# A change to a kernel

A Trainium2 kernel in raw Bass. Each change is traced through the code before it is run; then its result is given, and at the end why.

## The inputs

From the reference program:

~~~python
kernel_name = 'mk_conv_preact_d2_conv_nhwc512_r2_5e03ec'
_drawn_inputs = setup_inputs
def setup_inputs(seed: int=0):
    np.random.seed(seed)
    _w = jnp.asarray
    def _rec_inputs():
        import jax
        import jax.numpy as jnp
        _gk = jax.random.key(seed)
        x = -0.0003929 + 0.9999 * jax.random.normal(jax.random.fold_in(_gk, 1), (8, 32, 32, 256), jnp.float32)
        return x
    x = _rec_inputs()
    def _L0_conv_setup():
        import jax, jax.numpy as jnp
        import numpy as np
        DIM = 256
        NUM_HEADS = 8
        B, NW, W = (8, 32, 32)
        key = jax.random.key(seed)
        k1, k2, k3 = jax.random.split(key, 3)
        x = jax.random.normal(k1, (B, NW, W, DIM), dtype=jnp.float32)
        w_qkv = jax.random.normal(k2, (DIM, 3 * DIM), dtype=jnp.float32) * DIM ** (-0.5)
        w_proj = jax.random.normal(k3, (DIM, DIM), dtype=jnp.float32) * DIM ** (-0.5)
        b_proj = jnp.zeros((DIM,), dtype=jnp.float32)
        return {'x': x, 'w_qkv': w_qkv, 'w_proj': w_proj, 'b_proj': b_proj}
    _L0_conv_all = _L0_conv_setup()
    _L0_conv_in = {k: v for k, v in _L0_conv_all.items() if k in ('w_qkv', 'w_proj', 'b_proj')}
    del _L0_conv_all
    def _L1_conv_setup():
        import jax, jax.numpy as jnp
        import numpy as np
        key = jax.random.key(seed)
        k1, k2, k3, k4, k5 = jax.random.split(key, 5)
        B, H, W, C = (4, 32, 32, 256)
        ratio = 8
        d = C // ratio
        x = jax.random.normal(k1, (B, H, W, C), dtype=jnp.float32)
        Wq = jax.random.normal(k2, (C, d), dtype=jnp.float32) * np.sqrt(2.0 / C)
        Wk = jax.random.normal(k3, (C, d), dtype=jnp.float32) * np.sqrt(2.0 / C)
        Wv = jax.random.normal(k4, (C, C), dtype=jnp.float32) * np.sqrt(2.0 / C)
        gamma = jax.random.normal(k5, (1,), dtype=jnp.float32)
        return {'x': x, 'Wq': Wq, 'Wk': Wk, 'Wv': Wv, 'gamma': gamma}
    _L1_conv_all = _L1_conv_setup()
    _L1_conv_in = {k: v for k, v in _L1_conv_all.items() if k in ('Wq', 'Wk', 'Wv', 'gamma')}
    del _L1_conv_all
    return {'x': x, 'L0_conv_w_qkv': _L0_conv_in['w_qkv'], 'L0_conv_w_proj': _L0_conv_in['w_proj'], 'L0_conv_b_proj': _L0_conv_in['b_proj'], 'L1_conv_Wq': _L1_conv_in['Wq'], 'L1_conv_Wk': _L1_conv_in['Wk'], 'L1_conv_Wv': _L1_conv_in['Wv'], 'L1_conv_gamma': _L1_conv_in['gamma']}
def setup_inputs(seed=0):
    import zlib
    import numpy as np
    out = dict(_drawn_inputs(seed))
    spreads = {'L0_conv_b_proj': (0.0, 0.1)}
    factors = {}
    for name, (base, spread) in spreads.items():
        noise = np.random.default_rng([zlib.crc32(name.encode()), seed]).standard_normal(out[name].shape)
        drawn = base * np.exp(spread * noise) if base else spread * noise
        out[name] = jnp.asarray(drawn.astype(out[name].dtype))
    for name, factor in factors.items():
        out[name] = (out[name] * factor).astype(out[name].dtype)
    return out
~~~

## The kernel

This version passes the check below. Parts that the changes do not touch are left out, as marked.

~~~python
import concourse.bass as bass
from concourse import mybir
from contextlib import ExitStack
F32 = mybir.dt.float32
F16 = mybir.dt.float16
ALU = mybir.AluOpType
ACT = mybir.ActivationFunctionType
X = mybir.AxisListType.X
P = 128
IMAGES, TOKENS, CH = 8, 1024, 256
TILES = TOKENS // P
CT = CH // P
CHUNK = 512
CHUNKS = TOKENS // CHUNK
TPC = CHUNK // P
HEADS, DH = 8, 32
WIN = 32
GROUP = 8
DVE_HIGH = (1, 3, 4)
VCOL = CH + 2
EPS = 1e-5
ROW_SCALE = 2.0 ** 15
def nth(b, per, n):
    return b * per + n
def build(nc, x, w_qkv, w_proj, b_proj, wq1, wk1, wv1, gamma, ident_d, group_d, masks_d, out):
    x_v = x.rearrange("b (t y) w c -> b t (y w) c", t=TILES)
    out_v = out.rearrange("b (t y) w c -> b t (y w) c", t=TILES)
    with ExitStack() as ctx:
        def sb(name, shape, dt=F32):
            return ctx.enter_context(nc.sbuf_tensor(name, shape, dt))
        def sem(name):
            return ctx.enter_context(nc.semaphore(name))
# ... lines 33 to 92 left out
        pa = ctx.enter_context(nc.psum_tensor("pa", [P, 4, CHUNK], F32))
        pb = ctx.enter_context(nc.psum_tensor("pb", [P, 4, CHUNK], F32))
# ... lines 95 to 123 left out
        a_oh = sem("a_oh")
        a_ol = sem("a_ol")
        a_ox = sem("a_ox")
        b_copy = sem("b_copy")
        b_qk = sem("b_qk")
        b_qkh = sem("b_qkh")
        b_qkl = sem("b_qkl")
        b_stack = sem("b_stack")
        b_v = sem("b_v")
        b_vh = sem("b_vh")
        b_vl = sem("b_vl")
        b_s = sem("b_s")
        b_max = sem("b_max")
# ... lines 137 to 146 left out
        b_yfac = sem("b_yfac")
        b_y = sem("b_y")
        b_out = [sem(f"b_out{j}") for j in range(4)]
        n_ = {k: {e: sem(f"{k}n_{e}") for e in (
# ... lines 151 to 161 left out
            "r",
            "nb",
            "xn",
            "nh",
            "nl",
        )} for k in "ab"}
        bufs = {"a": dict(src=xin, xT=a_xT, xn=xn32, nh=a_nh, nl=a_nl, ps=pa, col=384, **norm["a"], **{"s_" + k: v for k, v in n_["a"].items()}),
                "b": dict(src=x1, xT=b_xT, xn=xn32, nh=b_nh, nl=b_nl, ps=pb, col=0, **norm["b"], **{"s_" + k: v for k, v in n_["b"].items()})}
        def after(eng, s, value):
            if not (isinstance(value, int) and value <= 0):
                eng.wait_ge(s, value)
        def all_steps(eng, first, second):
            def peeled(half, i):
                half(i, *(0 <= n < IMAGES for n in (i, i - 1, i + 1, i + 2)))
            for i in range(-1, 2):
                peeled(first, i)
                peeled(second, i)
            with eng.Fori(2, IMAGES - 3) as i:
                first(i, True, True, True, True)
                second(i, True, True, True, True)
            for i in range(IMAGES - 3, IMAGES + 1):
                peeled(first, i)
                peeled(second, i)
        def split3(out_ap, lhs, rhs, start=True, stop=True):
            (lh, ll), (rh, rl) = lhs, rhs
            nc.tensor.matmul(out_ap, lh, rh, start=start, stop=False)
            nc.tensor.matmul(out_ap, lh, rl, start=False, stop=False)
            return nc.tensor.matmul(out_ap, ll, rh, start=False, stop=stop)
        def last_image(b):
            return isinstance(b, int) and b == IMAGES - 1
        def result_bank(b, it):
            if last_image(b):
                it = it % 6
                return pa[:, it, :] if it < 4 else pb[:, it - 2, :]
            return pb[:, 2 + it % 2, :]
        def out_banks(g):
            return pa[:].rearrange("p w (t g su i) -> p g (w t) su i", t=TILES, g=2, i=4)[:, g]
        def out_parts(part, g):
            return o_src[:].rearrange("p s u l g (n i) -> p l g n (s u) i", i=4)[:, part, g]
        def store_pair(eng, b, j):
            dst = out_v[b] if isinstance(b, int) else out_v[bass.ds(b, 1)].rearrange("o t p c -> (o t) p c")
            eng.wait_ge(b_y, nth(b, 8, 2 * j + 2))
            eng.nop(nofuse=True)
            eng.dma_start(dst[2 * j:2 * j + 2].rearrange("t p c -> p t c"), y[:, 2 * j:2 * j + 2, :]).then_inc(b_out[j], 16)
        block = ctx.enter_context(nc.Block())
        @block.sync
        def _(sp):
            sp.dma_start(ident[:], ident_d).then_inc(s_const, 16)
            def load(b):
                for c in range(CHUNKS):
                    after(sp, n_["a"]["tr"], nth(b, 4, 0))
                    sp.nop(nofuse=True)
                    after(sp, a_xb, nth(b, 1, 0))
                    sp.nop(nofuse=True)
                    src = x_v[b] if isinstance(b, int) else x_v[bass.ds(b, 1)].rearrange("o t p c -> (o t) p c")
                    sp.dma_start(xin[:, c * TPC:(c + 1) * TPC, :],
                                 src[c * TPC:(c + 1) * TPC].rearrange("t p c -> p t c")).then_inc(a_load[c], 16)
            def b_stacks(b):
                sp.wait_ge(b_qkl, nth(b, 2, 2))
                sp.nop(nofuse=True)
                after(sp, b_st, nth(b, 8, 0))
                sp.nop(nofuse=True)
                sp.dma_start(q_stack[0:64, :], qk_hl[0:64, :]).then_inc(b_stack, 16)
                sp.dma_start(k_stack[32:96, :], qk_hl[64:128, :]).then_inc(b_stack, 16)
                sp.dma_start(q_stack[64:96, :], qk_hl[0:32, :]).then_inc(b_stack, 16)
                sp.dma_start(k_stack[0:32, :], qk_hl[64:96, :]).then_inc(b_stack, 16)
            def a_regroup(b):
                sp.wait_ge(a_ol, nth(b, 2, 2))
                sp.nop(nofuse=True)
                after(sp, a_y, nth(b, 4, 0))
                sp.nop(nofuse=True)
                for r in range(4):
                    for s in range(4):
                        sp.dma_start(o_dst[32 * s:32 * s + 32, r], o_src[32 * r:32 * r + 32, s]).then_inc(a_ox, 16)
            def first(i, b, o, m, f):
                for j in range(3):
                    if o: store_pair(sp, i - 1, j)
            def second(i, b, o, m, f):
                if m: a_regroup(i + 1)
                if f and not (isinstance(i, int) and i + 3 >= IMAGES): load(i + 3)
                if m: b_stacks(i + 1)
            sp.dma_start(wp_f, w_proj.rearrange("(a p) n -> p a n", p=P)).then_inc(s_wp, 16)
            for n, w in enumerate((wq1, wq1, wk1, wk1)):
                sp.dma_start(wqk1_f[:, :, n * 32:(n + 1) * 32], w.rearrange("(a p) n -> p a n", p=P)).then_inc(s_wqk1, 16)
            load(0)
            second(-2, False, False, False, True)
            all_steps(sp, first, second)
            for j in range(4):
                sp.wait_ge(b_out[j], nth(IMAGES, 16, 0))
        @block.tensor
        def _(pe):
            def transposes(k, b, jobs):
                u = bufs[k]
                for j in jobs:
                    c, ct = divmod(j, CT)
                    if k == "a":
                        bank = j
                        pe.wait_ge(a_load[c], nth(b, 16, 16))
                        after(pe, a_sub, nth(b, 2, 0))
                    else:
                        bank = 2 + j % 2
                        pe.wait_ge(a_x1, nth(b, 4, 2 * (c + 1)))
                        if j < 2:
                            after(pe, b_vl, nth(b, 4, j - 1))
                        else:
                            pe.wait_ge(u["s_xt"], nth(b, 4, j - 1))
                    for t in range(TPC):
                        last = nc.tensor.transpose(u["ps"][:, bank, t * P:(t + 1) * P],
                                                   u["src"][:, c * TPC + t, ct * P:(ct + 1) * P], ident[:])
                    last.then_inc(u["s_tr"], 1)
            def group_mean(k, b):
                u = bufs[k]
                pe.wait_ge(u["s_mv"], nth(b, 2, 2))
                if k == "a":
                    after(pe, b_qkl, nth(b, 2, -2))
                nc.tensor.matmul(pb[:, 2, u["col"]:u["col"] + CT], group_avg[:], u["mv"][:, :, 0], start=True, stop=True).then_inc(u["s_gm"], 1)
            def group_var(k, b):
                u = bufs[k]
                pe.wait_ge(u["s_var"], nth(b, 1, 1))
                nc.tensor.matmul(pb[:, 3, u["col"]:u["col"] + CT], group_avg[:], u["e"][:], start=True, stop=True).then_inc(u["s_gv"], 1)
            def project_T(out_ap, wh, wl, cols, c, nh, nl):
                tok = slice(c * CHUNK, (c + 1) * CHUNK)
                for ct in range(CT):
                    last = split3(out_ap, (wh[:, ct, cols], wl[:, ct, cols]), (nh[:, ct, tok], nl[:, ct, tok]),
                                  start=(ct == 0), stop=(ct == CT - 1))
                return last
            def project(out_ap, lhs, wh, wl, cols):
                for ct in range(CT):
                    last = split3(out_ap, (lhs[0][:, ct], lhs[1][:, ct]), (wh[:, ct, cols], wl[:, ct, cols]),
                                  start=(ct == 0), stop=(ct == CT - 1))
                return last
            def a_project_qk(b, c, ds):
                for d in ds:
                    pe.wait_ge(n_["a"]["nl"], nth(b, 4, 2 * c + 2))
                    if c == 0:
                        after(pe, a_ol, nth(b, 2, 0))
                    elif d < 2:
                        pe.wait_ge(a_qe, nth(b, 4, d + 1))
                    elif isinstance(b, int) and b == 0:
                        pe.wait_ge(a_ke, nth(b, 4, d - 1))
                    else:
                        pe.wait_ge(a_x1, nth(b, 4, d - 3))
                    project_T(pa[:, d, :], wqkv_h, wqkv_l, slice(d * P, (d + 1) * P), c, a_nh, a_nl).then_inc(a_qk, 1)
            def a_project_v(b, js):
                for j in js:
                    if j < 2:
                        after(pe, b_exp, nth(b, 8, -8))
                    else:
                        pe.wait_ge(a_ve, nth(b, 4, j - 1))
                    for t in range(2):
                        tok = slice((2 * j + t) * P, (2 * j + t + 1) * P)
                        last = project(pb[:, j % 2, t * CH:(t + 1) * CH], (a_nh[:, :, tok], a_nl[:, :, tok]),
                                       wqkv_h, wqkv_l, slice(2 * CH, 3 * CH))
                    last.then_inc(a_v, 1)
            def a_scores(b, ts):
                if ts[0] == 0:
                    pe.wait_ge(a_qe, nth(b, 4, 4))
                    pe.wait_ge(a_ke, nth(b, 4, 4))
                    pe.nop(nofuse=True)
                if ts[0] == TPC:
                    pe.wait_ge(a_sub, nth(b, 2, 1))
                    pe.nop(nofuse=True)
                for t in ts:
                    for g in range(2):
                        for w in range(4):
                            n = t * 4 + w
                            tok = slice(n * WIN, (n + 1) * WIN)
                            for r in range(4):
                                rows = slice(32 * r, 32 * r + 32)
                                col = (2 * (t % TPC) + g) * WIN
                                last = nc.tensor.matmul(pa[32 * w:32 * w + 32, r, col:col + WIN],
                                                        qkT[rows, g, tok], qkT[rows, 2 + g, tok], start=True, stop=True)
                if ts[-1] % TPC == TPC - 1:
                    last.then_inc(a_s, 1)
            def a_output(b, b_next, ts):
                if ts[0] == 0:
                    pe.wait_ge(a_pt, nth(b, 2, 2))
                    pe.nop(nofuse=True)
                    if b_next:
                        pe.wait_ge(n_["a"]["xt"], nth(b, 4, 8))
                        pe.nop(nofuse=True)
                for t in ts:
                    for g in range(2):
                        for r in range(4):
                            h = 4 * g + r
                            blk = (r * 8 + 2 * (t % TPC) + g) * WIN
                            for w in range(4):
                                rows = slice(32 * w, 32 * w + 32)
                                col = (2 * t + g) * WIN
                                last = nc.tensor.matmul(pa[32 * r:32 * r + 32, w, col:col + WIN], v_tok[rows, t, h * DH:(h + 1) * DH],
                                                        pT[rows, t // TPC, blk:blk + WIN], start=True, stop=True)
                if ts[-1] == TILES - 1:
                    last.then_inc(a_o, 1)
            def a_projection(b, b_next, js):
                for j in js:
                    pe.wait_ge(a_ox, nth(b, 256, 256))
                    if j >= 2:
                        pe.wait_ge(a_x1, nth(b, 4, j - 1))
                    elif b_next:
                        pe.wait_ge(a_ke, nth(b, 4, j + 5))
                    for t in range(2):
                        h = 2 * j + t
                        lhs = [o_dst[:, h % 4, :, part, h // 4, :] for part in (0, 1)]
                        last = project(pa[:, 2 + j % 2, t * CH:(t + 1) * CH], lhs, wp_h, wp_l, slice(0, CH))
                    last.then_inc(a_y, 1)
            def b_project_qk(b, c):
                pe.wait_ge(n_["b"]["nl"], nth(b, 4, 2 * c + 2))
                project_T(pb[:, 2 + c, :], wqk1_h, wqk1_l, slice(0, P), c, b_nh, b_nl).then_inc(b_qk, 1)
            def b_project_v(b, f, js):
                for j in js:
                    if f and j == 0:
                        pe.wait_ge(n_["a"]["ve"], nth(b, 1, 3))
                    if j < 2:
                        after(pe, b_y, nth(b, 8, j - 1))
                    else:
                        pe.wait_ge(b_vl, nth(b, 4, j - 1))
                    for t in range(2):
                        tok = slice((2 * j + t) * P, (2 * j + t + 1) * P)
                        last = project(pb[:, 2 + j % 2, t * CH:(t + 1) * CH], (b_nh[:, :, tok], b_nl[:, :, tok]), wv1_h, wv1_l, slice(0, CH))
                    last.then_inc(b_v, 1)
            def b_energy(b, it, b_next):
                pe.wait_ge(b_stack, nth(b, 64, 64))
                if it == 0 and b_next:
                    pe.wait_ge(a_ve, nth(b, 4, 8))
                elif it == 0:
                    after(pe, b_exp, nth(b, 8, 0))
                else:
                    pe.wait_ge(b_max, nth(b, 8, it))
                for c in range(CHUNKS):
                    last = nc.tensor.matmul(pb[:, c, :], k_stack[0:96, it * P:(it + 1) * P],
                                            q_stack[0:96, c * CHUNK:(c + 1) * CHUNK], start=True, stop=True)
                last.then_inc(b_s, 1)
            def b_max_rows(b):
                pe.wait_ge(b_dup, nth(b, 1, 1))
                for it in range(TILES):
                    last = nc.tensor.matmul(pb[96:98, it // TPC, (it % TPC) * P:(it % TPC + 1) * P],
                                            max_dup[:, it, :], ident[:], start=True, stop=True)
                last.then_inc(b_row, 1)
            def b_energy_T(b, jt):
                if jt == 0:
                    pe.wait_ge(b_rowl, nth(b, 1, 1))
                else:
                    pe.wait_ge(b_exp, nth(b, 8, jt))
                for c in range(CHUNKS):
                    last = nc.tensor.matmul(pb[:, c, :], q_stack[0:98, jt * P:(jt + 1) * P],
                                            k_stack[0:98, c * CHUNK:(c + 1) * CHUNK], start=True, stop=True)
                last.then_inc(b_st, 1)
            def b_output(b, it, b_next, jts=range(TILES)):
                if last_image(b):
                    pe.wait_ge(b_el, nth(b, 8, jts[-1] + 1))
                    if it >= 6:
                        pe.wait_ge(b_y, nth(b, 8, it - 5))
                elif jts[0] == 0:
                    pe.wait_ge(b_el, nth(b, 8, 8))
                    if it >= 2:
                        pe.wait_ge(b_y, nth(b, 8, it - 1))
                    elif b_next:
                        pe.wait_ge(b_qkl, nth(b, 2, 3 + it))
                    else:
                        pe.wait_ge(b_vl, nth(b, 4, 4))
                rows = slice(it * P, (it + 1) * P)
                for jt in jts:
                    last = split3(result_bank(b, it)[:, 0:CH + 1], (e_h[:, jt, rows], e_l[:, jt, rows]),
                                  (v_h[:, jt, 0:CH + 1], v_l[:, jt, 0:CH + 1]), start=(jt == 0), stop=(jt == TILES - 1))
                if jts[-1] == TILES - 1:
                    last.then_inc(b_pv, 1)
            def first(i, b, o, m, f):
                for it in range(4):
                    if o and not last_image(i - 1): b_output(i - 1, it, b, range(0, 4))
                    if m and it < 2: a_scores(i + 1, (2 * it + 4,))
                    if b and it == 1: b_energy(i, 0, m)
                    if f and it == 3: transposes("a", i + 2, range(4))
                    if o and not last_image(i - 1): b_output(i - 1, it, b, range(4, 8))
                    if b and it >= 1: b_energy(i, it, m)
                    if m and it < 2: a_scores(i + 1, (2 * it + 5,))
                for it in range(4, 8):
                    if o and last_image(i - 1):
                        if it >= 6: b_output(i - 1, it, b)
                        continue
                    if o: b_output(i - 1, it, b, range(0, 4))
                    late = it == 4 and not f
                    if m and not late: a_output(i + 1, f, (2 * it - 8,))
                    if b and it == 7: b_energy(i, it, m)
                    if m and it == 7: a_output(i + 1, f, (7,))
                    if o: b_output(i - 1, it, b, range(4, 8))
                    if m and late: a_output(i + 1, f, (0,))
                    if m and it < 7: a_output(i + 1, f, (2 * it - 7,))
                    if b and it < 7: b_energy(i, it, m)
                    if f and it == 4: group_mean("a", i + 2)
                    if f and it == 5: group_var("a", i + 2)
            def outputs_behind(b, jts):
                for jt in jts:
                    if jt == 0:
                        pe.wait_ge(b_vl, nth(b, 4, 4))
                    for it in range(6):
                        b_output(b, it, False, (jt,))
            def second(i, b, o, m, f):
                if b: b_max_rows(i)
                if b: b_project_v(i, f, (0, 1))
                if b: b_energy_T(i, 0)
                if b: b_project_v(i, f, (2,))
                if f: a_project_qk(i + 2, 0, (0,))
                if b: b_energy_T(i, 1)
                if f: a_project_qk(i + 2, 0, (1,))
                if b and not f: b_project_v(i, f, (3,))
                if b: b_energy_T(i, 2)
                if f: a_project_qk(i + 2, 0, (2, 3))
                if b: b_energy_T(i, 3)
                if f: a_project_qk(i + 2, 1, (0,))
                if last_image(i): outputs_behind(i, (0,))
                if b: b_energy_T(i, 4)
                if b and f: b_project_v(i, f, (3,))
                if last_image(i): outputs_behind(i, (1,))
                if f: a_project_qk(i + 2, 1, (1,))
                if b: b_energy_T(i, 5)
                if last_image(i): outputs_behind(i, (2,))
                if m: a_projection(i + 1, f, (0, 1))
                if b: b_energy_T(i, 6)
                if last_image(i): outputs_behind(i, (3,))
                if m: a_projection(i + 1, f, (2,))
                if m: transposes("b", i + 1, (0, 1))
                if m: a_projection(i + 1, f, (3,))
                if b: b_energy_T(i, 7)
                if last_image(i): outputs_behind(i, range(4, 8))
                if f: a_project_qk(i + 2, 1, (2,))
                if f: a_project_qk(i + 2, 1, (3,))
                if m: transposes("b", i + 1, (2, 3))
                for j in range(4):
                    if f: a_scores(i + 2, (j,))
                    if m and j == 1: group_var("b", i + 1)
                    if f: a_project_v(i + 2, (j,))
                    if m and j == 0: group_mean("b", i + 1)
                for c in range(CHUNKS):
                    if m: b_project_qk(i + 1, c)
            pe.wait_ge(s_const, 80)
            pe.wait_ge(s_wmax, 1)
            nc.tensor.transpose(pb[0:5, 0, 0:P], wmax[:], ident[:]).then_inc(s_wmaxT, 1)
            pe.wait_ge(s_diag, 1)
            nc.tensor.matmul(pb[:, 1, 0:5], ones5[:], wmax_diag[:], start=True, stop=True).then_inc(s_unit_ps, 1)
            first(-2, False, False, False, True)
            pe.wait_ge(s_ready, 1)
            second(-2, False, False, False, True)
            pe.wait_ge(s_ready, 5)
            pe.wait_ge(s_pool, 5)
            all_steps(pe, first, second)
        @block.scalar
        def _(act):
            def copy_T(k, b, jobs):
                u = bufs[k]
                for j in jobs:
                    c, ct = divmod(j, CT)
                    act.wait_ge(u["s_tr"], nth(b, 4, j + 1))
                    nc.scalar.activation(u["xT"][:, ct, c * CHUNK:(c + 1) * CHUNK], u["ps"][:, j if k == "a" else 2 + j % 2, :], ACT.Copy).then_inc(u["s_xt"], 1)
            def normalise(k, b, last):
                u = bufs[k]
                act.wait_ge(u["s_nb"], nth(b, 1, 1))
                for c in range(CHUNKS):
                    for ct in range(CT):
                        j = c * CT + ct
                        if last is not None:
                            act.wait_ge(n_[last[0]]["nl"], nth(last[1], 4, j + 1))
                        if k == "a":
                            src = u["xT"][:, ct, :].rearrange("p (w t k) -> p t w k", w=4, k=WIN)[:, c * TPC:(c + 1) * TPC]
                            dst = u["xn"][:, j, :].rearrange("p (t w k) -> p t w k", w=4, k=WIN)
                        else:
                            src, dst = u["xT"][:, ct, c * CHUNK:(c + 1) * CHUNK], u["xn"][:, j, :]
                        nc.scalar.activation(dst, src, ACT.Identity,
                                             scale=u["r"][:, ct:ct + 1], bias=u["nb"][:, ct:ct + 1]).then_inc(u["s_xn"], 1)
            def a_copy_q(b, c):
                for d in range(2):
                    act.wait_ge(a_qk, nth(b, 8, 4 * c + d + 1))
                    after(act, a_s, nth(b, 2, 0))
                    for u in range(2):
                        last = nc.scalar.activation(
                            qkT[:, d, c * CHUNK:(c + 1) * CHUNK].rearrange("p (n s u i) -> p u n s i", s=4, u=2, i=4)[:, u],
                            pa[:, d, :].rearrange("p (n i u s) -> p u n s i", s=4, u=2, i=4)[:, u], ACT.Copy, scale=f_q[:, 0:1])
                    last.then_inc(a_qe, 1)
            def a_copy_v(b, js):
                for j in js:
                    act.wait_ge(a_v, nth(b, 4, j + 1))
                    after(act, a_o, nth(b, 1, 0))
                    nc.scalar.activation(v_tok[:, 2 * j:2 * j + 2, :].rearrange("p t n -> p (t n)"), pb[:, j % 2, :], ACT.Copy).then_inc(a_ve, 1)
            def a_exponential(b, c):
                act.wait_ge(a_sub, nth(b, 2, c + 1))
                nc.scalar.activation(s32[:, c, :], s32[:, c, :], ACT.Exp).then_inc(a_exp, 1)
            def a_out_high(b):
                act.wait_ge(a_o, nth(b, 1, 1))
                after(act, a_ox, nth(b, 256, 0))
                for g in range(2):
                    last = nc.scalar.activation(out_parts(0, g), out_banks(g), ACT.Copy)
                last.then_inc(a_oh, 1)
            def b_qk_high(b):
                for c in range(CHUNKS):
                    act.wait_ge(b_qk, nth(b, 2, c + 1))
                    nc.scalar.activation(qk_h[:, c * CHUNK:(c + 1) * CHUNK], pb[:, 2 + c, :], ACT.Copy).then_inc(b_qkh, 1)
            def b_v_high(b, js):
                for j in js:
                    act.wait_ge(b_v, nth(b, 4, j + 1))
                    after(act, b_pv, nth(b, 8, 0))
                    nc.scalar.activation(v_h[:, 2 * j:2 * j + 2, 0:CH], pb[:, 2 + j % 2, :].rearrange("p (t n) -> p t n", t=2), ACT.Copy).then_inc(b_vh, 1)
            def b_row_high(b):
                act.wait_ge(b_row, nth(b, 1, 1))
                nc.scalar.activation(max_row[96:98, :], pb[96:98, 0:2, :].rearrange("p a n -> p (a n)"), ACT.Copy).then_inc(b_rowh, 1)
            def b_exponential(b, jt):
                act.wait_ge(b_st, nth(b, 8, jt + 1))
                after(act, b_el, nth(b, 8, jt - 1))
                src = pb[:, 0:2, :].rearrange("p a n -> p (a n)")
                if jt not in DVE_HIGH:
                    nc.scalar.activation(e_h[:, jt, :], src, ACT.Exp, scale=f_energy[:, 0:1])
                nc.scalar.activation(e32[:, jt % 2, :], src, ACT.Exp, scale=f_energy[:, 0:1]).then_inc(b_exp, 1)
            def first(i, b, o, m, f):
                if m: a_exponential(i + 1, 1)
                if f: copy_T("a", i + 2, range(4))
                if f: normalise("a", i + 2, ("b", i) if b else ("a", i + 1) if m else None)
                if m: a_out_high(i + 1)
            def second(i, b, o, m, f):
                if b: b_row_high(i)
                if b: b_v_high(i, (0, 1))
                if b: b_exponential(i, 0)
                if o: store_pair(act, i - 1, 3)
                if b: b_exponential(i, 1)
                if b: b_v_high(i, (2,) if f else (2, 3))
                if b: b_exponential(i, 2)
                if f: a_copy_q(i + 2, 0)
                if b: b_exponential(i, 3)
                if b: b_exponential(i, 4)
                if b and f: b_v_high(i, (3,))
                if f: a_copy_q(i + 2, 1)
                for jt in range(5, 7):
                    if b: b_exponential(i, jt)
                if m: copy_T("b", i + 1, (0, 1))
                if b: b_exponential(i, 7)
                if m: copy_T("b", i + 1, (2, 3))
                if f: a_copy_v(i + 2, (0, 1))
                if m: normalise("b", i + 1, ("a", i + 2) if f else ("b", i))
                if f: a_copy_v(i + 2, (2, 3))
                if m: b_qk_high(i + 1)
                if f: a_exponential(i + 2, 0)
# ... lines 600 to 605 left out
            def weights_high(ns):
                for n in ns:
                    w, h, l, u = scaled[n]
                    nc.scalar.activation(h, w, ACT.Copy, scale=unit_inv[:, u:u + 1]).then_inc(s_high, 1)
# ... lines 610 to 616 left out
        def _(dve):
            def stats(k, b, chunks=range(CHUNKS)):
                u = bufs[k]
                for c in chunks:
                    for ct in range(CT):
                        dve.wait_ge(u["s_xt"], nth(b, 4, c * CT + ct + 1))
                        nc.vector.bn_stats(u["st"][:, ct, c, :], u["xT"][:, ct, c * CHUNK:(c + 1) * CHUNK]).then_inc(u["s_bn"], 1)
                if chunks[-1] != CHUNKS - 1:
                    return
                dve.wait_ge(u["s_bn"], nth(b, 4, 4))
                dve.nop(nofuse=True)
                for ct in range(CT):
                    nc.vector.bn_aggr(u["mv"][:, ct, :], u["st"][:, ct].rearrange("p c s -> p (c s)")).then_inc(u["s_mv"], 1)
            def group_mean(k, b):
                u = bufs[k]
                dve.wait_ge(u["s_gm"], nth(b, 1, 1))
                nc.vector.tensor_scalar(u["gm"][:], pb[:, 2, u["col"]:u["col"] + CT], -1.0, None, ALU.mult).then_inc(u["s_gmc"], 1)
                dve.wait_ge(u["s_gmc"], nth(b, 1, 1))
                nc.vector.tensor_tensor(u["d"][:], u["mv"][:, :, 0], u["gm"][:], ALU.add).then_inc(u["s_dev"], 1)
                dve.wait_ge(u["s_dev"], nth(b, 1, 1))
                nc.vector.tensor_tensor(u["e"][:], u["d"][:], u["d"][:], ALU.mult).then_inc(u["s_sq"], 1)
                dve.wait_ge(u["s_sq"], nth(b, 1, 1))
                nc.vector.tensor_tensor(u["e"][:], u["e"][:], u["mv"][:, :, 1], ALU.add).then_inc(u["s_var"], 1)
            def group_scale(k, b):
                u = bufs[k]
                dve.wait_ge(u["s_gv"], nth(b, 1, 1))
                nc.vector.tensor_scalar(u["ve"][:], pb[:, 3, u["col"]:u["col"] + CT], EPS, None, ALU.add).then_inc(u["s_ve"], 1)
            def norm_high(k, b):
                u = bufs[k]
                for c in range(CHUNKS):
                    for ct in range(CT):
                        j = c * CT + ct
                        dve.wait_ge(u["s_xn"], nth(b, 4, j + 1))
                        after(dve, a_v if k == "a" else b_v, nth(b, 4, 0))
                        nc.vector.tensor_copy(u["nh"][:, ct, c * CHUNK:(c + 1) * CHUNK], u["xn"][:, j, :]).then_inc(u["s_nh"], 1)
            def a_copy_k(b, c):
                for d in range(2, 4):
                    dve.wait_ge(a_qk, nth(b, 8, 4 * c + d + 1))
                    after(dve, a_s, nth(b, 2, 0))
                    nc.vector.tensor_copy(qkT[:, d, c * CHUNK:(c + 1) * CHUNK], pa[:, d, :]).then_inc(a_ke, 1)
            heads4 = dict(n=8, k=WIN)
            def a_maximum(b, c):
                dve.wait_ge(a_s, nth(b, 2, c + 1))
                s = pa[:, :, 0:CH].rearrange("p r (n k) -> p r n k", **heads4)
                m = a_rmax[:, c, :].rearrange("p (r n) -> p r n", r=4)
                nc.vector.tensor_reduce(m, s, X, ALU.max).then_inc(a_max, 1)
                dve.wait_ge(a_max, nth(b, 2, c + 1))
                nc.vector.tensor_tensor(s32[:, c, :].rearrange("p (r n k) -> p r n k", r=4, k=WIN), s,
                                        m.unsqueeze(3).broadcast_to([P, 4, 8, WIN]), ALU.subtract).then_inc(a_sub, 1)
            def a_row_sum(b, c):
                dve.wait_ge(a_exp, nth(b, 2, c + 1))
                nc.vector.tensor_reduce(a_rsum[:, c, :], s32[:, c, :].rearrange("p (n k) -> p n k", k=WIN), X, ALU.add).then_inc(a_sum, 1)
                dve.wait_ge(a_sum, nth(b, 2, c + 1))
                nc.vector.reciprocal(a_rinv[:, c, :], a_rsum[:, c, :]).then_inc(a_inv, 1)
            def a_transpose(b, c):
                dve.wait_ge(a_prob, nth(b, 2, c + 1))
                after(dve, a_o, nth(b, 1, 0))
                nc.vector.transpose(pT[:, c, :], s32[:, c, :]).then_inc(a_pt, 1)
            def a_out_low(b, g):
                dve.wait_ge(a_oh, nth(b, 1, 1))
                nc.vector.tensor_tensor(out_parts(1, g), out_banks(g), out_parts(0, g), ALU.subtract).then_inc(a_ol, 1)
            def a_residual(b, js):
                dve.wait_ge(a_xb, nth(b, 1, 1))
                after(dve, n_["b"]["tr"], nth(b, 4, 0))
                for j in js:
                    after(dve, b_copy, nth(b, 4, j - 3))
                    dve.wait_ge(a_y, nth(b, 4, j + 1))
                    nc.vector.scalar_tensor_tensor(x1[:, 2 * j:2 * j + 2, :].rearrange("p t n -> p (t n)"), pa[:, 2 + j % 2, :], f_proj[:, 0:1],
                                                   xb[:, 2 * j:2 * j + 2, :].rearrange("p t n -> p (t n)"), ALU.mult, ALU.add).then_inc(a_x1, 1)
            def b_qk_low(b):
                after(dve, b_stack, nth(b, 64, 0))
                for c in range(CHUNKS):
                    dve.wait_ge(b_qkh, nth(b, 2, c + 1))
                    cols = slice(c * CHUNK, (c + 1) * CHUNK)
                    nc.vector.scalar_tensor_tensor(qk_hl[:, cols], qk_h[:, cols], masks[:, 0:1], pb[:, 2 + c, :],
                                                   ALU.mult, ALU.add).then_inc(b_qkl, 1)
            def b_v_low(b, js):
                for j in js:
                    dve.wait_ge(b_vh, nth(b, 4, j + 1))
                    nc.vector.tensor_tensor(v_l[:, 2 * j:2 * j + 2, 0:CH], pb[:, 2 + j % 2, :].rearrange("p (t n) -> p t n", t=2),
                                            v_h[:, 2 * j:2 * j + 2, 0:CH], ALU.subtract).then_inc(b_vl, 1)
            def b_maximum(b, it):
                dve.wait_ge(b_s, nth(b, 8, it + 1))
                nc.vector.tensor_reduce(max_neg[:, it:it + 1], pb[:, 0:2, :].rearrange("p a n -> p (a n)"),
                                        X, ALU.max, negate=True).then_inc(b_max, 1)
            def b_duplicate(b):
                dve.wait_ge(b_max, nth(b, 8, 8))
                nc.vector.tensor_scalar(max_dup[:], max_neg[:].unsqueeze(2).broadcast_to([P, TILES, 2]),
                                        1.0 / ROW_SCALE, None, ALU.mult).then_inc(b_dup, 1)
            def b_row_low(b):
                dve.wait_ge(b_rowh, nth(b, 1, 1))
                nc.vector.scalar_tensor_tensor(k_stack[96:98, :], max_row[96:98, :], masks[96:98, 1:2],
                                               pb[96:98, 0:2, :].rearrange("p a n -> p (a n)"), ALU.mult, ALU.add).then_inc(b_rowl, 1)
            def b_exp_low(b, jt):
                dve.wait_ge(b_exp, nth(b, 8, jt + 1))
                if jt in DVE_HIGH:
                    nc.vector.tensor_copy(e_h[:, jt, :], e32[:, jt % 2, :]).then_inc(b_eh, 1)
                    dve.wait_ge(b_eh, nth(b, len(DVE_HIGH), DVE_HIGH.index(jt) + 1))
                nc.vector.tensor_tensor(e_l[:, jt, :], e32[:, jt % 2, :], e_h[:, jt, :], ALU.subtract).then_inc(b_el, 1)
            def b_result(b, it):
                dve.wait_ge(b_copy, nth(b, 4, it // 2 + 1))
                dve.wait_ge(b_pv, nth(b, 8, it + 1))
                nc.vector.reciprocal(y_inv[:, it:it + 1], result_bank(b, it)[:, CH:CH + 1]).then_inc(b_yinv, 1)
                dve.wait_ge(b_yinv, nth(b, 8, it + 1))
                nc.vector.tensor_tensor(y_fac[:, it:it + 1], y_inv[:, it:it + 1], f_out[:, 0:1], ALU.mult).then_inc(b_yfac, 1)
                dve.wait_ge(b_yfac, nth(b, 8, it + 1))
                nc.vector.scalar_tensor_tensor(y[:, it, :], result_bank(b, it)[:, 0:CH], y_fac[:, it:it + 1], y[:, it, :],
                                               ALU.mult, ALU.add).then_inc(b_y, 1)
            def first(i, b, o, m, f):
                if m: a_row_sum(i + 1, 0)
                if o: b_result(i - 1, 0)
                if m: a_transpose(i + 1, 0)
                if b: b_maximum(i, 0)
                if b: b_maximum(i, 1)
                if o: b_result(i - 1, 1)
                if m: a_maximum(i + 1, 1)
                if b: b_maximum(i, 2)
                if m: a_row_sum(i + 1, 1)
                if o: b_result(i - 1, 2)
                if m: a_transpose(i + 1, 1)
                if b: b_maximum(i, 3)
                if o: b_result(i - 1, 3)
                if f: stats("a", i + 2)
                if b: b_maximum(i, 4)
                if f: group_mean("a", i + 2)
                if o: b_result(i - 1, 4)
                if b: b_maximum(i, 5)
                if f: group_scale("a", i + 2)
                if o: b_result(i - 1, 5)
                if b: b_maximum(i, 6)
                if f: norm_high("a", i + 2)
                if o: b_result(i - 1, 6)
                if b: b_maximum(i, 7)
                if b: b_duplicate(i)
                if o: b_result(i - 1, 7)
            def second(i, b, o, m, f):
                if m: a_out_low(i + 1, 0)
                if b: b_row_low(i)
                if b: b_v_low(i, (0,))
                if m: a_out_low(i + 1, 1)
                if b: b_v_low(i, (1,))
                if b: b_exp_low(i, 0)
                if b: b_v_low(i, (2,))
                if b: b_exp_low(i, 1)
                if b and not f: b_v_low(i, (3,))
                if b: b_exp_low(i, 2)
                if f: a_copy_k(i + 2, 0)
                if b: b_exp_low(i, 3)
                if b: b_exp_low(i, 4)
                if b and f: b_v_low(i, (3,))
                if m: a_residual(i + 1, (0,))
                if b: b_exp_low(i, 5)
                if m: a_residual(i + 1, (1, 2))
                if b: b_exp_low(i, 6)
                if m: a_residual(i + 1, (3,))
                if m: stats("b", i + 1, (0,))
                if f: a_copy_k(i + 2, 1)
                if m: stats("b", i + 1, (1,))
                if m: group_mean("b", i + 1)
                if b: b_exp_low(i, 7)
                if m: group_scale("b", i + 1)
                if m: norm_high("b", i + 1)
                if f: a_maximum(i + 2, 0)
                if m: b_qk_low(i + 1)
            chain = [0]
            def link(ins):
                chain[0] += 1
                ins.then_inc(s_chain, 1)
                dve.wait_ge(s_chain, chain[0])
# ... lines 786 to 791 left out
            dve.wait_ge(s_wmaxT, 1)
            link(nc.vector.tensor_reduce(wmax_all[:], pb[0:5, 0, 0:P], X, ALU.max))
            link(nc.vector.tensor_scalar(wmax_all[:], wmax_all[:], 1e-30, 2.0, ALU.max, ALU.mult))
            link(nc.vector.memset(ones5[:], 1.0))
            nc.vector.tensor_scalar(wmax_diag[:], ident[0:5, 0:5], wmax_all[:, 0:1], None, ALU.mult).then_inc(s_diag, 1)
            dve.wait_ge(s_unit_ps, 1)
            link(nc.vector.tensor_copy(unit[:], pb[:, 1, 0:5]))
            nc.vector.reciprocal(unit_inv[:], unit[:]).then_inc(s_unit, 1)
            link(nc.vector.scalar_tensor_tensor(f_q[:], unit[:, 0:1], DH ** -0.5, unit[:, 0:1], ALU.mult, ALU.mult))
# ... lines 801 to 803 left out
            def weights_low(ns):
                for n in ns:
                    w, h, l, u = scaled[n]
                    dve.wait_ge(s_high, n + 1)
                    nc.vector.scalar_tensor_tensor(l, w, unit_inv[:, u:u + 1], h, ALU.mult, ALU.subtract).then_inc(s_ready, 1)
            weights_low((0,))
            first(-2, False, False, False, True)
            weights_low(range(1, 5))
            second(-2, False, False, False, True)
            all_steps(dve, first, second)
        @block.gpsimd
        def _(pool):
            def rstd(k, b):
                u = bufs[k]
                pool.wait_ge(u["s_ve"], nth(b, 1, 1))
                nc.gpsimd.tensor_tensor(u["r"][:], u["ve"][:], minus_half[:], ALU.pow).then_inc(u["s_r"], 1)
                pool.wait_ge(u["s_r"], nth(b, 1, 1))
                nc.gpsimd.tensor_tensor(u["nb"][:], u["gm"][:], u["r"][:], ALU.mult).then_inc(u["s_nb"], 1)
            def norm_low(k, b):
                u = bufs[k]
                for c in range(CHUNKS):
                    for ct in range(CT):
                        j = c * CT + ct
                        cols = slice(c * CHUNK, (c + 1) * CHUNK)
                        pool.wait_ge(u["s_nh"], nth(b, 4, j + 1))
                        nc.gpsimd.tensor_tensor(u["nl"][:, ct, cols], u["xn"][:, j, :], u["nh"][:, ct, cols], ALU.subtract).then_inc(u["s_nl"], 1)
            def add_bias(b):
                for c in range(CHUNKS):
                    pool.wait_ge(a_load[c], nth(b, 16, 16))
                after(pool, a_x1, nth(b, 4, 0))
                nc.gpsimd.tensor_tensor(xb[:], xin[:], bias[:].unsqueeze(1).broadcast_to([P, TILES, CH]), ALU.add).then_inc(a_xb, 1)
            def a_probabilities(b, c):
                pool.wait_ge(a_inv, nth(b, 2, c + 1))
                v = s32[:, c, :].rearrange("p (n k) -> p n k", k=WIN)
                nc.gpsimd.tensor_tensor(v, v, a_rinv[:, c, :].unsqueeze(2).broadcast_to([P, 32, WIN]), ALU.mult).then_inc(a_prob, 1)
            def b_keep(b, j):
                pool.wait_ge(a_x1, nth(b, 4, j + 1))
                after(pool, b_out[j], nth(b, 16, 0))
                pool.nop(nofuse=True)
                nc.gpsimd.tensor_copy(y[:, 2 * j:2 * j + 2, :], x1[:, 2 * j:2 * j + 2, :]).then_inc(b_copy, 1)
            def first(i, b, o, m, f):
                if m: a_probabilities(i + 1, 0)
                if m: a_probabilities(i + 1, 1)
                if b: b_keep(i, 0)
                if f: rstd("a", i + 2)
                if f: norm_low("a", i + 2)
                for j in (1, 2):
                    if b: b_keep(i, j)
            def second(i, b, o, m, f):
                if b: b_keep(i, 3)
                if f: add_bias(i + 2)
                if m: rstd("b", i + 1)
                if m: norm_low("b", i + 1)
# ... lines 857 to 868 left out
_INS = ["x", "L0_conv_w_qkv", "L0_conv_w_proj", "L0_conv_b_proj", "L1_conv_Wq", "L1_conv_Wk", "L1_conv_Wv", "L1_conv_gamma"]
def kernel(**inputs):
# ... lines 871 to 883 left out
    args = [nc.dram_tensor(name, a.shape, _mybir.dt.from_np(a.dtype), kind="ExternalInput").ap() for name, a in arrays.items()]
    out = nc.dram_tensor("out_0", (IMAGES, 32, 32, CH), _mybir.dt.float32, kind="ExternalOutput").ap()
# ... lines 886 to 889 left out
~~~

## The check

Each version is built for the chip and then run in the instruction-level simulator with its race detector on. The run must end, and the outputs must be finite and agree with the reference within bounds. A version can fail by a data race, a semaphore race, a deadlock, NaN or inf, wrong values, a read of memory that it has not written, or a refusal by the build. The simulator fills memory that was never written with NaN and refuses most reads of bytes that still belong to an earlier tile. The race detector takes semaphore waits and drains, with what follows from them, as order. Queue order serves between TensorE's matmuls and transposes, except in the row-tile case below; on another engine it does not order a compute instruction's write after an earlier compute instruction's read, whatever the distance. It also counts as data races, when nothing orders them, two engines on one PSUM bank and 32-partition quadrant, reads included; two matmuls from different row tiles of one tiling mode into one bank and quadrant; and two Pool instructions in which different Q7 cores both read or both write the same 16 partitions, the cores being counted from each operand's start partition. A wait on an engine's compute instruction covers its earlier compute instructions. Most reads of SBUF or PSUM bytes last written under another tensor's name are refused, padding included.

## Change 1, to the kernel above

~~~diff
--- before.py
+++ after.py
@@ -189,11 +189,15 @@
             return nc.tensor.matmul(out_ap, ll, rh, start=False, stop=stop)
         def last_image(b):
             return isinstance(b, int) and b == IMAGES - 1
+        def early(b):
+            if isinstance(b, int) and b >= IMAGES - 2:
+                return 6 if last_image(b) else 2
+            return 0
         def result_bank(b, it):
             if last_image(b):
                 it = it % 6
                 return pa[:, it, :] if it < 4 else pb[:, it - 2, :]
-            return pb[:, 2 + it % 2, :]
+            return pa[:, it, :] if it < early(b) else pb[:, 2 + it % 2, :]
         def out_banks(g):
             return pa[:].rearrange("p w (t g su i) -> p g (w t) su i", t=TILES, g=2, i=4)[:, g]
         def out_parts(part, g):
@@ -406,19 +410,17 @@
                     last = nc.tensor.matmul(pb[:, c, :], q_stack[0:98, jt * P:(jt + 1) * P],
                                             k_stack[0:98, c * CHUNK:(c + 1) * CHUNK], start=True, stop=True)
                 last.then_inc(b_st, 1)
-            def b_output(b, it, b_next, jts=range(TILES)):
-                if last_image(b):
+            def b_output(b, it, jts=range(TILES)):
+                if it < early(b):
                     pe.wait_ge(b_el, nth(b, 8, jts[-1] + 1))
-                    if it >= 6:
-                        pe.wait_ge(b_y, nth(b, 8, it - 5))
                 elif jts[0] == 0:
                     pe.wait_ge(b_el, nth(b, 8, 8))
-                    if it >= 2:
+                    if last_image(b):
+                        pe.wait_ge(b_y, nth(b, 8, it - 5))
+                    elif it >= early(b) + 2:
                         pe.wait_ge(b_y, nth(b, 8, it - 1))
-                    elif b_next:
-                        pe.wait_ge(b_qkl, nth(b, 2, 3 + it))
                     else:
-                        pe.wait_ge(b_vl, nth(b, 4, 4))
+                        pe.wait_ge(b_qkl, nth(b, 2, 3 + it % 2))
                 rows = slice(it * P, (it + 1) * P)
                 for jt in jts:
                     last = split3(result_bank(b, it)[:, 0:CH + 1], (e_h[:, jt, rows], e_l[:, jt, rows]),
@@ -427,23 +429,22 @@
                     last.then_inc(b_pv, 1)
             def first(i, b, o, m, f):
                 for it in range(4):
-                    if o and not last_image(i - 1): b_output(i - 1, it, b, range(0, 4))
+                    out_tile = it + early(i - 1) if o else TILES
+                    if out_tile < TILES: b_output(i - 1, out_tile, range(0, 4))
                     if m and it < 2: a_scores(i + 1, (2 * it + 4,))
                     if b and it == 1: b_energy(i, 0, m)
                     if f and it == 3: transposes("a", i + 2, range(4))
-                    if o and not last_image(i - 1): b_output(i - 1, it, b, range(4, 8))
+                    if out_tile < TILES: b_output(i - 1, out_tile, range(4, 8))
                     if b and it >= 1: b_energy(i, it, m)
                     if m and it < 2: a_scores(i + 1, (2 * it + 5,))
                 for it in range(4, 8):
-                    if o and last_image(i - 1):
-                        if it >= 6: b_output(i - 1, it, b)
-                        continue
-                    if o: b_output(i - 1, it, b, range(0, 4))
+                    out_tile = it + early(i - 1) if o else TILES
                     late = it == 4 and not f
+                    if out_tile < TILES: b_output(i - 1, out_tile, range(0, 4))
                     if m and not late: a_output(i + 1, f, (2 * it - 8,))
                     if b and it == 7: b_energy(i, it, m)
                     if m and it == 7: a_output(i + 1, f, (7,))
-                    if o: b_output(i - 1, it, b, range(4, 8))
+                    if out_tile < TILES: b_output(i - 1, out_tile, range(4, 8))
                     if m and late: a_output(i + 1, f, (0,))
                     if m and it < 7: a_output(i + 1, f, (2 * it - 7,))
                     if b and it < 7: b_energy(i, it, m)
@@ -451,10 +452,11 @@
                     if f and it == 5: group_var("a", i + 2)
             def outputs_behind(b, jts):
                 for jt in jts:
-                    if jt == 0:
+                    if jt == 0 and early(b):
                         pe.wait_ge(b_vl, nth(b, 4, 4))
-                    for it in range(6):
-                        b_output(b, it, False, (jt,))
+                        pe.wait_ge(a_ol, nth(min(b + 1, IMAGES - 1), 2, 2))
+                    for it in range(early(b)):
+                        b_output(b, it, (jt,))
             def second(i, b, o, m, f):
                 if b: b_max_rows(i)
                 if b: b_project_v(i, f, (0, 1))
@@ -468,21 +470,20 @@
                 if f: a_project_qk(i + 2, 0, (2, 3))
                 if b: b_energy_T(i, 3)
                 if f: a_project_qk(i + 2, 1, (0,))
-                if last_image(i): outputs_behind(i, (0,))
+                outputs_behind(i, (0,))
                 if b: b_energy_T(i, 4)
                 if b and f: b_project_v(i, f, (3,))
-                if last_image(i): outputs_behind(i, (1,))
+                outputs_behind(i, (1,))
                 if f: a_project_qk(i + 2, 1, (1,))
                 if b: b_energy_T(i, 5)
-                if last_image(i): outputs_behind(i, (2,))
+                outputs_behind(i, (2,))
                 if m: a_projection(i + 1, f, (0, 1))
                 if b: b_energy_T(i, 6)
-                if last_image(i): outputs_behind(i, (3,))
+                outputs_behind(i, (3,))
                 if m: a_projection(i + 1, f, (2,))
                 if m: transposes("b", i + 1, (0, 1))
                 if m: a_projection(i + 1, f, (3,))
                 if b: b_energy_T(i, 7)
-                if last_image(i): outputs_behind(i, range(4, 8))
                 if f: a_project_qk(i + 2, 1, (2,))
                 if f: a_project_qk(i + 2, 1, (3,))
                 if m: transposes("b", i + 1, (2, 3))
@@ -491,6 +492,7 @@
                     if m and j == 1: group_var("b", i + 1)
                     if f: a_project_v(i + 2, (j,))
                     if m and j == 0: group_mean("b", i + 1)
+                outputs_behind(i, range(4, 8))
                 for c in range(CHUNKS):
                     if m: b_project_qk(i + 1, c)
             pe.wait_ge(s_const, 80)
@@ -722,33 +724,36 @@
                 dve.wait_ge(b_yfac, nth(b, 8, it + 1))
                 nc.vector.scalar_tensor_tensor(y[:, it, :], result_bank(b, it)[:, 0:CH], y_fac[:, it:it + 1], y[:, it, :],
                                                ALU.mult, ALU.add).then_inc(b_y, 1)
+            def b_results(b, n):
+                for it in range(0 if n == 0 else n + early(b), min(n + early(b) + 1, TILES)):
+                    b_result(b, it)
             def first(i, b, o, m, f):
                 if m: a_row_sum(i + 1, 0)
-                if o: b_result(i - 1, 0)
+                if o: b_results(i - 1, 0)
                 if m: a_transpose(i + 1, 0)
                 if b: b_maximum(i, 0)
                 if b: b_maximum(i, 1)
-                if o: b_result(i - 1, 1)
+                if o: b_results(i - 1, 1)
                 if m: a_maximum(i + 1, 1)
                 if b: b_maximum(i, 2)
                 if m: a_row_sum(i + 1, 1)
-                if o: b_result(i - 1, 2)
+                if o: b_results(i - 1, 2)
                 if m: a_transpose(i + 1, 1)
                 if b: b_maximum(i, 3)
-                if o: b_result(i - 1, 3)
+                if o: b_results(i - 1, 3)
                 if f: stats("a", i + 2)
                 if b: b_maximum(i, 4)
                 if f: group_mean("a", i + 2)
-                if o: b_result(i - 1, 4)
+                if o: b_results(i - 1, 4)
                 if b: b_maximum(i, 5)
                 if f: group_scale("a", i + 2)
-                if o: b_result(i - 1, 5)
+                if o: b_results(i - 1, 5)
                 if b: b_maximum(i, 6)
                 if f: norm_high("a", i + 2)
-                if o: b_result(i - 1, 6)
+                if o: b_results(i - 1, 6)
                 if b: b_maximum(i, 7)
                 if b: b_duplicate(i)
-                if o: b_result(i - 1, 7)
+                if o: b_results(i - 1, 7)
             def second(i, b, o, m, f):
                 if m: a_out_low(i + 1, 0)
                 if b: b_row_low(i)
~~~

### Trace

**1. The diff, hunk by hunk.**
- `early(b)`: new helper. It gives 6 for the last image, 2 for other ints at or above IMAGES - 2 = 6, and 0 otherwise.
- `result_bank`: tiles below `early(b)` of image 6 move from pb banks 2/3 to pa banks 0/1.
- `b_output`: drops `b_next`; waits on b_el, b_y and b_qkl are reselected; the b_vl fallback goes.
- PE `first`: output tile becomes `it + early(i - 1)`.
- `outputs_behind`: gains an a_ol wait and loops over `range(early(b))`.
- PE `second`: calls lose `if last_image(i)`; the range(4, 8) call moves behind the a_scores/a_project_v loop.
- DVE: `b_results(b, n)` replaces `b_result` in `first`.

**2. Which steps exist.** `all_steps` peels i = -1, 0, 1, runs i = 2, 3, 4 in Fori, then peels 5, 6, 7, 8. The flags (b, o, m, f) at i = 6 are T,T,T,F. At i = 7 they are T,T,F,F. At i = 8 they are F,T,F,F. PE also calls `second(-2, ...)`.

**3. Image 6, first write to pa 0/1.** Does a reader of pa still hold these banks? `outputs_behind(6, (0,))` waits b_vl 28 and a_ol `nth(7, 2, 2)` = 16. a_ol 16 is the second `a_out_low(7, ...)`, which itself follows a_oh, so the ACT and DVE reads of `out_banks` are finished. In second(6), `a_projection(7)` uses `pa[:, 2 + j % 2]`, banks 2 and 3, and f is false, so no a_project_qk or a_scores touches pa. The `wait_ge(a_ol, ...)` line closes it.

**4. Can those waits be met at i = 6?** b_vl 28 needs `b_project_v(6, f, (3,))`. With f false it is issued before `b_energy_T(6, 2)`, so it is ahead. The calls then need b_el 49, 50, 51 and 52, and each matching b_energy_T is ahead in the PE stream. The moved range(4, 8) call needs b_el 56, thus `b_exp_low(6, 7)`. On DVE that stands after `group_mean("b", 7)`, whose matmul PE has already issued. `b_energy_T(6, 7)` is ahead too. No cycle appears here.

**5. Accumulation.** Tile 0 holds bank pa 0 and tile 1 holds pa 1, each with start at jt = 0 and stop at jt = 7. The projections between them open groups in banks 2 and 3. The Trainium skill's PSUM page makes a start matmul clear bits only in its own bank and quadrants, so the open sums survive.

**6. first(7), remaining tiles of image 6.** `out_tile` = 2..7 for it = 0..5, then 8 and 9, which are skipped.
- Tile 2 waits b_el 56 and b_qkl `nth(6, 2, 3)` = 15; tile 3 waits b_qkl 16. Both come from `b_qk_low(7)` in second(6), the last reader of pb 2/3.
- Tile 4 waits b_y `nth(6, 8, 3)` = 51, the result of tile 2 in the same bank. Tile 7 waits 54, tile 5.

b_pv rises in order: 49, 50 from behind, then 51 to 56.

**7. DVE for image 6.** `b_results(6, 0)` covers tiles 0, 1, 2; n = 1 gives 3; n = 5 gives 7; n = 6 and 7 give empty ranges. Could this tangle with b_maximum? PE issues tile 3, energy 1, tile 4, energy 2. DVE reads tiles 0-2, max 0, max 1, tile 3, max 2, tile 4. Tile 4 needs only b_y 51, already given. No cycle. `b_keep(6, 0..3)` is in earlier Pool steps, so b_copy is met.

**8. Image 7 overwrites pa 0/1.** Does DVE still read tile 0 of image 6? `outputs_behind(7, (0,))` waits b_vl 32. That is a DVE instruction in second(7), behind all of first(7)'s b_results and behind `a_residual(7)`. A wait on it covers both. a_ol at `min(8, 7)` is 16, already met. For pb 2/3, b_vl 32 covers the last `b_v_low`, which waited for b_vh.

**9. first(8), image 7.** `early(7)` = 6, so tiles 6 and 7 run at it = 0 and 1, waiting b_y `nth(7, 8, 1)` = 57 and 58. DVE `b_results(7, 0)` spans tiles 0 to 6, giving 57 after tile 0. Banks are pa 0 and pa 1 through `it % 6`. `b_results(7, 1)` handles tile 7. All consistent.

**10. Unguarded calls for other i.** For i in Fori `isinstance(b, int)` is false and `early` gives 0; i = -2 to 5 also gives 0. The `and early(b)` test blocks the waits and `range(0)` blocks the matmuls. What about i = 8? `second(8, False, True, False, False)` now reaches `outputs_behind(i, (0,))` with no flag. In `early(8)`, `isinstance(8, int) and 8 >= 6` holds and `last_image(8)` is false since 8 != 7, so it returns 2.

**11. Following i = 8.** jt = 0 and `early(8)` = 2, so PE executes `pe.wait_ge(b_vl, nth(8, 4, 4))`, a threshold of 36. b_vl is raised once per j in `b_v_low`, four times per image under `if b`, so images 0 to 7 give 8 * 4 = 32. DVE's second(8) has b false and adds none. The printed waits 4 * b + 4 agree with a count starting at zero. The value stays at 32 and PE never passes. Behind it would be b_el `nth(8, 8, 1)` = 65 against a maximum of 64.

**12. Weighing.** The left-out lines hold setup and tensors; nothing printed suggests another b_vl increment. The pa reuse and the new tile order close in steps 3 to 9, with no race found ahead. The finding that remains is certain on every schedule: after all real work, PE blocks in second(8) at b_vl >= 36. The forecast is a hang, whether found at build or when the simulator stops.

Verdict before the run: it deadlocks (chance of passing: 3 in 100).

### Result

The version deadlocked.

~~~text
DeadlockException: Deadlock detected!
simulate(): machine quiescent with 5 timeline(s) still parked — deadlock:
  The program has branches, so an instruction said to be still to come may never run.
  Core 0: PE is stuck at I-7086 (EventSemaphore, just before kernel.py:187): b_vl (Sem143) is 32 and must be >= 36. Everything found on this core that adds to it has run; DVE I-9447 (TensorTensor, kernel.py:698) is the last in program order.
  Core 0: ACT is stuck at I-9875 (EventSemaphore, just after kernel.py:209): barrier_Pool_Activation_PE_DVE_SP_release (Sem97) is 0 and must be >= 1. PL I-9884 (EventSemaphore) would add 4, but comes 1 instruction after I-9883, where PL is stuck.
  Core 0: PL is stuck at I-9883 (EventSemaphore, just after kernel.py:848): barrier_Pool_Activation_PE_DVE_SP_gather (Sem96) is 3 and must be >= 4. PE I-9876 (Drain, just after kernel.py:189) would add 1, but comes 50 instructions after I-7086, where PE is stuck.
  Core 0: DVE is stuck at I-9879 (EventSemaphore, just after kernel.py:725): barrier_Pool_Activation_PE_DVE_SP_release (Sem97) is 0 and must be >= 1. PL I-9884 (EventSemaphore) would add 4, but comes 1 instruction after I-9883, where PL is stuck.
  Core 0: SP is stuck at I-9881 (EventSemaphore): barrier_Pool_Activation_PE_DVE_SP_release (Sem97) is 0 and must be >= 1. PL I-9884 (EventSemaphore) would add 4, but comes 1 instruction after I-9883, where PL is stuck.
~~~

## Trying a fix

Steps 10 and 11 found this: in second(8) the unguarded outputs_behind(8, (0,)) sees early(8) = 2, and PE parks with b_vl (Sem143) at 32 against 36. The helper needs an upper bound on the image number, which covers every call.

~~~diff
--- before.py
+++ after.py
@@ -191,5 +191,5 @@
             return isinstance(b, int) and b == IMAGES - 1
         def early(b):
-            if isinstance(b, int) and b >= IMAGES - 2:
+            if isinstance(b, int) and IMAGES - 2 <= b < IMAGES:
                 return 6 if last_image(b) else 2
             return 0
~~~

With early(8) = 0, outputs_behind issues neither waits nor matmuls for image 8, and PE reaches the closing barrier. Images 6 and 7 keep 2 and 6, so no other count moves. The remaining risk is a fault that the deadlock hid, such as wrong values from pa banks 0 and 1. Their earlier readers are covered by a_ol 16 for image 6 and by b_vl 32 for image 7, so a pass is likely. Chance of passing: 93 in 100.

The patched version passed the check.

The pass confirms the cause: with the bound in `early`, the program ends, and no race or second fault stood behind the hang in the simulator; the patched version was not run on a chip. The patch cures the fault, adds no order and gives up no part of the change, since images 6 and 7 keep 2 and 6. Guarding the `outputs_behind` calls in `second` with `if b` would do as well; no run tested that.

## Why change 1 failed

A wait for at least a count can pass only if the increments in the whole program reach that count. That comes from the code's arithmetic, and the message bears it out. Before the change, `if last_image(i)` stood before each `outputs_behind` call, so the step past the last image never reached the wait. By the code a chip would hang too (not run): the Trainium skill's page on debugging hangs lists unsatisfiable semaphore waits as a cause.

The trace in hindsight. Steps 10 and 11 decided it, and both hold. "Behind it would be b_el `nth(8, 8, 1)` = 65 against a maximum of 64" recounts correctly, though PE never gets there. The PSUM reuse and ordering arguments of steps 3 to 9 concern code that the repair leaves alone; the pass of the patched version supports them in the simulator only. Step 12 noted lines left out, and the message settles that doubt: nothing further adds to b_vl.

To carry over. When a call-site guard such as `if last_image(i)` is moved into a helper's range test, evaluate the helper at every index the peeled loop passes, including those past the last image, and compare each wait's threshold with the total of its increments.
